# Reassigning PSUM banks for the shared-expert output and the slot-to-expert lookup in the routed FFN

A Trainium2 kernel in raw Bass, reviewed for correctness before it was run.

## The reference

~~~python
import numpy as np
import jax
import jax.numpy as jnp
def _softmax(x, axis=-1):
    return jax.nn.softmax(x, axis=axis)
def _gelu(x):
    return jax.nn.gelu(x, approximate=True)
def _silu(x):
    return jax.nn.silu(x)
def _sigmoid(x):
    return jax.nn.sigmoid(x)
def _layernorm(x, axis=-1, eps=1e-05):
    m = jnp.mean(x, axis=axis, keepdims=True)
    v = jnp.var(x, axis=axis, keepdims=True)
    return (x - m) / jnp.sqrt(v + eps)
def _scatter_add(tgt, idx, src, axis=0):
    return tgt.at[idx].add(src)
def _segment_sum(src, seg, n):
    return jax.ops.segment_sum(src, seg, n)
kernel_name = 'mk_macaron_d1_jaxref_r8_19df3a'
def setup_inputs(seed: int=0):
    np.random.seed(seed)
    _w = jnp.asarray
    def _L0_attn_setup():
        import jax, jax.numpy as jnp
        import numpy as np
        EMBED = 256
        HEADS = 16
        HEAD_DIM = EMBED // HEADS
        CHUNK = 128
        BASE = 10000.0
        EPS = 1e-06
        def _alibi_log_decay(h):
            slopes = 2.0 ** (-8.0 * (jnp.arange(h, dtype=jnp.float32) + 1.0) / h)
            return -slopes
        def _lrpe_rotate(x):
            b, n, h, d = x.shape
            half = d // 2
            theta = BASE ** (-2.0 * jnp.arange(half, dtype=jnp.float32) / d)
            ang = jnp.arange(n, dtype=jnp.float32)[:, None] * theta[None, :]
            cos = jnp.cos(ang)[None, :, None, :]
            sin = jnp.sin(ang)[None, :, None, :]
            x1, x2 = (x[..., :half], x[..., half:])
            return jnp.concatenate([x1 * cos - x2 * sin, x1 * sin + x2 * cos], axis=-1)
        def _lightning_attn(q, k, v, log_lam):
            b, n, h, d = q.shape
            C = CHUNK
            nc = n // C
            qc = q.reshape(b, nc, C, h, d).transpose(1, 0, 2, 3, 4)
            kc = k.reshape(b, nc, C, h, d).transpose(1, 0, 2, 3, 4)
            vc = v.reshape(b, nc, C, h, d).transpose(1, 0, 2, 3, 4)
            i = jnp.arange(C, dtype=jnp.float32)
            diff = i[:, None] - i[None, :]
            D = jnp.where(diff[None] >= 0, jnp.exp(log_lam[:, None, None] * diff[None]), 0.0)
            decay_q = jnp.exp(log_lam[None, :] * (i[:, None] + 1.0))
            decay_k = jnp.exp(log_lam[None, :] * (C - 1.0 - i[:, None]))
            lam_C = jnp.exp(log_lam * C)
            def step(S, qkv):
                qi, ki, vi = qkv
                scores = jnp.einsum('bthd,bshd->bhts', qi, ki) * D[None]
                o_intra = jnp.einsum('bhts,bshd->bthd', scores, vi)
                o_inter = jnp.einsum('bthd,bhde->bthe', qi * decay_q[None, :, :, None], S)
                S_new = lam_C[None, :, None, None] * S + jnp.einsum('bshd,bshe->bhde', ki * decay_k[None, :, :, None], vi)
                return (S_new, o_intra + o_inter)
            S0 = jnp.zeros((b, h, d, d), q.dtype)
            _, o = jax.lax.scan(step, S0, (qc, kc, vc))
            return o.transpose(1, 0, 2, 3, 4).reshape(b, n, h, d)
        def _gated_group_rmsnorm(o, gate, weight):
            b, n, d = o.shape
            x = o * jax.nn.sigmoid(gate)
            xg = x.reshape(b, n, HEADS, HEAD_DIM)
            ms = jnp.mean(xg * xg, axis=-1, keepdims=True)
            xg = xg * jax.lax.rsqrt(ms + EPS)
            return xg.reshape(b, n, d) * weight
        key = jax.random.key(seed)
        ks = jax.random.split(key, 8)
        b, n, d = (2, 256, EMBED)
        std = 0.02
        return {'x': jax.random.normal(ks[0], (b, n, d), jnp.float32), 'Wq': jax.random.normal(ks[1], (d, d), jnp.float32) * std, 'Wk': jax.random.normal(ks[2], (d, d), jnp.float32) * std, 'Wv': jax.random.normal(ks[3], (d, d), jnp.float32) * std, 'Wo': jax.random.normal(ks[4], (d, d), jnp.float32) * std, 'Wg1': jax.random.normal(ks[5], (d, HEAD_DIM), jnp.float32) * std, 'Wg2': jax.random.normal(ks[6], (HEAD_DIM, d), jnp.float32) * std, 'norm_weight': jnp.ones((d,), jnp.float32)}
    _L0_attn_in = _L0_attn_setup()
    def _L0_ffn_setup():
        import jax, jax.numpy as jnp
        import numpy as np
        N_GROUP = 8
        TOPK_GROUP = 3
        TOP_K = 6
        ROUTED_SCALE = 1.0
        key = jax.random.key(seed)
        ks = jax.random.split(key, 8)
        B, S, H, I, E = (2, 256, 256, 128, 32)
        SI = 2 * I
        s = 0.02
        return {'hidden_states': jax.random.normal(ks[0], (B, S, H), jnp.float32), 'gate_weight': jax.random.normal(ks[1], (E, H), jnp.float32) * s, 'w1': jax.random.normal(ks[2], (E, I, H), jnp.float32) * s, 'w2': jax.random.normal(ks[3], (E, H, I), jnp.float32) * s, 'w3': jax.random.normal(ks[4], (E, I, H), jnp.float32) * s, 'sw1': jax.random.normal(ks[5], (SI, H), jnp.float32) * s, 'sw2': jax.random.normal(ks[6], (H, SI), jnp.float32) * s, 'sw3': jax.random.normal(ks[7], (SI, H), jnp.float32) * s}
    _L0_ffn_in = _L0_ffn_setup()
    _d = {'L0_attn_x': _L0_attn_in['x'], 'L0_attn_Wq': _L0_attn_in['Wq'], 'L0_attn_Wk': _L0_attn_in['Wk'], 'L0_attn_Wv': _L0_attn_in['Wv'], 'L0_attn_Wo': _L0_attn_in['Wo'], 'L0_attn_Wg1': _L0_attn_in['Wg1'], 'L0_attn_Wg2': _L0_attn_in['Wg2'], 'L0_attn_norm_weight': _L0_attn_in['norm_weight'], 'L0_ffn_gate_weight': _L0_ffn_in['gate_weight'], 'L0_ffn_w1': _L0_ffn_in['w1'], 'L0_ffn_w2': _L0_ffn_in['w2'], 'L0_ffn_w3': _L0_ffn_in['w3'], 'L0_ffn_sw1': _L0_ffn_in['sw1'], 'L0_ffn_sw2': _L0_ffn_in['sw2'], 'L0_ffn_sw3': _L0_ffn_in['sw3']}
    _x0 = _d['L0_attn_x']
    _d['L0_attn_x'] = jax.random.normal(jax.random.fold_in(jax.random.key(seed), 1), (2, 1024, 256), dtype=_x0.dtype)
    del _x0
    return _d
def reference(L0_attn_x, L0_attn_Wq, L0_attn_Wk, L0_attn_Wv, L0_attn_Wo, L0_attn_Wg1, L0_attn_Wg2, L0_attn_norm_weight, L0_ffn_gate_weight, L0_ffn_w1, L0_ffn_w2, L0_ffn_w3, L0_ffn_sw1, L0_ffn_sw2, L0_ffn_sw3):
    def _L0_attn_ref(x, Wq, Wk, Wv, Wo, Wg1, Wg2, norm_weight):
        import jax, jax.numpy as jnp
        import numpy as np
        EMBED = 256
        HEADS = 16
        HEAD_DIM = EMBED // HEADS
        CHUNK = 128
        BASE = 10000.0
        EPS = 1e-06
        def _alibi_log_decay(h):
            slopes = 2.0 ** (-8.0 * (jnp.arange(h, dtype=jnp.float32) + 1.0) / h)
            return -slopes
        def _lrpe_rotate(x):
            b, n, h, d = x.shape
            half = d // 2
            theta = BASE ** (-2.0 * jnp.arange(half, dtype=jnp.float32) / d)
            ang = jnp.arange(n, dtype=jnp.float32)[:, None] * theta[None, :]
            cos = jnp.cos(ang)[None, :, None, :]
            sin = jnp.sin(ang)[None, :, None, :]
            x1, x2 = (x[..., :half], x[..., half:])
            return jnp.concatenate([x1 * cos - x2 * sin, x1 * sin + x2 * cos], axis=-1)
        def _lightning_attn(q, k, v, log_lam):
            b, n, h, d = q.shape
            C = CHUNK
            nc = n // C
            qc = q.reshape(b, nc, C, h, d).transpose(1, 0, 2, 3, 4)
            kc = k.reshape(b, nc, C, h, d).transpose(1, 0, 2, 3, 4)
            vc = v.reshape(b, nc, C, h, d).transpose(1, 0, 2, 3, 4)
            i = jnp.arange(C, dtype=jnp.float32)
            diff = i[:, None] - i[None, :]
            D = jnp.where(diff[None] >= 0, jnp.exp(log_lam[:, None, None] * diff[None]), 0.0)
            decay_q = jnp.exp(log_lam[None, :] * (i[:, None] + 1.0))
            decay_k = jnp.exp(log_lam[None, :] * (C - 1.0 - i[:, None]))
            lam_C = jnp.exp(log_lam * C)
            def step(S, qkv):
                qi, ki, vi = qkv
                scores = jnp.einsum('bthd,bshd->bhts', qi, ki) * D[None]
                o_intra = jnp.einsum('bhts,bshd->bthd', scores, vi)
                o_inter = jnp.einsum('bthd,bhde->bthe', qi * decay_q[None, :, :, None], S)
                S_new = lam_C[None, :, None, None] * S + jnp.einsum('bshd,bshe->bhde', ki * decay_k[None, :, :, None], vi)
                return (S_new, o_intra + o_inter)
            S0 = jnp.zeros((b, h, d, d), q.dtype)
            _, o = jax.lax.scan(step, S0, (qc, kc, vc))
            return o.transpose(1, 0, 2, 3, 4).reshape(b, n, h, d)
        def _gated_group_rmsnorm(o, gate, weight):
            b, n, d = o.shape
            x = o * jax.nn.sigmoid(gate)
            xg = x.reshape(b, n, HEADS, HEAD_DIM)
            ms = jnp.mean(xg * xg, axis=-1, keepdims=True)
            xg = xg * jax.lax.rsqrt(ms + EPS)
            return xg.reshape(b, n, d) * weight
        b, n, d = x.shape
        q = (x @ Wq).reshape(b, n, HEADS, HEAD_DIM)
        k = (x @ Wk).reshape(b, n, HEADS, HEAD_DIM)
        v = (x @ Wv).reshape(b, n, HEADS, HEAD_DIM)
        q = jax.nn.silu(q)
        k = jax.nn.silu(k)
        q = _lrpe_rotate(q)
        k = _lrpe_rotate(k)
        log_lam = _alibi_log_decay(HEADS)
        o = _lightning_attn(q, k, v, log_lam).reshape(b, n, d)
        gate = x @ Wg1 @ Wg2
        o = _gated_group_rmsnorm(o, gate, norm_weight)
        return o @ Wo
    def _L0_ffn_ref(hidden_states, gate_weight, w1, w2, w3, sw1, sw2, sw3):
        import jax, jax.numpy as jnp
        import numpy as np
        N_GROUP = 8
        TOPK_GROUP = 3
        TOP_K = 6
        ROUTED_SCALE = 1.0
        B, S, H = hidden_states.shape
        x = hidden_states.reshape(-1, H)
        T = x.shape[0]
        E = gate_weight.shape[0]
        logits = x.astype(jnp.float32) @ gate_weight.astype(jnp.float32).T
        scores = jax.nn.softmax(logits, axis=-1)
        per_group = E // N_GROUP
        group_scores = scores.reshape(T, N_GROUP, per_group).max(axis=-1)
        _, group_idx = jax.lax.top_k(group_scores, TOPK_GROUP)
        group_mask = jax.nn.one_hot(group_idx, N_GROUP, dtype=scores.dtype).sum(axis=1)
        score_mask = jnp.repeat(group_mask, per_group, axis=1)
        tmp_scores = jnp.where(score_mask > 0, scores, 0.0)
        topk_weight, topk_idx = jax.lax.top_k(tmp_scores, TOP_K)
        topk_weight = topk_weight / (topk_weight.sum(axis=-1, keepdims=True) + 1e-20)
        topk_weight = topk_weight * ROUTED_SCALE
        combine = jnp.zeros((T, E), scores.dtype).at[jnp.arange(T)[:, None], topk_idx].add(topk_weight)
        def body(acc, ws):
            ew1, ew2, ew3, ce = ws
            h = jax.nn.silu(x @ ew1.T) * (x @ ew3.T)
            return (acc + ce[:, None] * (h @ ew2.T), None)
        y, _ = jax.lax.scan(body, jnp.zeros_like(x), (w1, w2, w3, combine.T))
        shared = jax.nn.silu(x @ sw1.T) * (x @ sw3.T) @ sw2.T
        return (y + shared).reshape(B, S, H)
    x = L0_attn_x
    x = x + 0.5 * _L0_ffn_ref(_layernorm(x, axis=-1), L0_ffn_gate_weight, L0_ffn_w1, L0_ffn_w2, L0_ffn_w3, L0_ffn_sw1, L0_ffn_sw2, L0_ffn_sw3)
    x = x + _L0_attn_ref(_layernorm(x, axis=-1), L0_attn_Wq, L0_attn_Wk, L0_attn_Wv, L0_attn_Wo, L0_attn_Wg1, L0_attn_Wg2, L0_attn_norm_weight)
    x = x + 0.5 * _L0_ffn_ref(_layernorm(x, axis=-1), L0_ffn_gate_weight, L0_ffn_w1, L0_ffn_w2, L0_ffn_w3, L0_ffn_sw1, L0_ffn_sw2, L0_ffn_sw3)
    return x
_drawn_inputs = setup_inputs
def setup_inputs(seed=0):
    import zlib
    import numpy as np
    out = dict(_drawn_inputs(seed))
    spreads = {'L0_attn_norm_weight': (1.0, 0.2)}
    factors = {'L0_attn_Wg1': 8.0,
     'L0_attn_Wg2': 8.0,
     'L0_ffn_gate_weight': 8.0,
     'L0_ffn_w1': 8.0,
     'L0_ffn_w2': 8.0,
     'L0_ffn_w3': 8.0,
     'L0_ffn_sw1': 3.466,
     'L0_ffn_sw2': 3.456,
     'L0_ffn_sw3': 3.446}
    for name, (base, spread) in spreads.items():
        noise = np.random.default_rng([zlib.crc32(name.encode()), seed]).standard_normal(out[name].shape)
        drawn = base * np.exp(spread * noise) if base else spread * noise
        out[name] = jnp.asarray(drawn.astype(out[name].dtype))
    for name, factor in factors.items():
        out[name] = (out[name] * factor).astype(out[name].dtype)
    return out
~~~

## The kernel before

This version failed with a data race:

~~~text
PsumBankConflict: PSUM bank conflict (core 0): PE WRITE(bank0) and the earlier Activation READ(bank0) both use PSUM bank 0, partitions 0-31, and nothing orders them: the earlier instruction is Activation instruction #45 and engine PE is only synchronized with Activation instructions through #44. Two engines may not access one 2048-byte PSUM bank within the same 32-partition quadrant at the same time, reads included and whether or not their bytes overlap (here partitions 0-127 on Activation and 0-127 on PE): the bank is one single-ported RAM per partition and the hardware does not arbitrate. On trn2 the NEFF runs to completion and NRT reports TRAINIUM_NC_ERROR_TYPE_PSUM_COLLISION (NRT_EXEC_COMPLETED_WITH_ERR, code 1004), a colliding read can return corrupted data and a colliding Activation or DVE write is mostly dropped; measured for every pairing of a PE write, an Activation read or write and a DVE read or write in one block, clean across quadrants and across banks. Order the two with a semaphore wait, or put them on different banks. (neuron-cc's scheduler fences such pairs, in a pass concourse does not run; Tile serializes the accesses to each PSUM bank.)
Prior Instruction I-704 : ACT Activation wait:S[s_y_0]>=4 out=[dt.float32@back_0_set+768:[[4096, 128], [1, 256]]] in=[dt.float32@bank0_set+256:[[512, 128], [1, 256]], 0, 0.5, 0] func=ActivationFunctionType.Identity  update:S[s_yc_0]++1
[cut]
~~~

Parts that the change does not touch are left out, as marked.

~~~python
import numpy as np
import concourse.bass as bass
from concourse import mybir
from contextlib import ExitStack
F32 = mybir.dt.float32
F16 = mybir.dt.float16
I32 = mybir.dt.int32
ALU = mybir.AluOpType
ACT = mybir.ActivationFunctionType
AX = mybir.AxisListType
P = 128
B, N, H = 2, 1024, 256
T = B * N
NT = T // P
KC = H // P
E, I = 32, 128
NG, TOPG, TOPK = 8, 3, 6
EG = E // NG
SI = 256
HEADS, HD = 16, 16
HC = P // HD
CH = N // P
ST = (T * TOPK + E * (P - 1)) // P
ST += ST % 2
NQ = ST // 2
LN_EPS, RMS_EPS = 1e-5, 1e-6
WE = KC * 2 * I
WG = EG * WE
RX = 8
AHEAD = 4
RY = 2
KEEP = 2
PADG, PADE = 2 * NG - TOPG, E + 8 - TOPK
TB, KS = 512, SI // P
QKV = 3 * H
SLOT = 48
SPARE = 32
ROOT = 10
RB = 2
# ... lines 40 to 47 left out
CONST, CONST_W = constant_layout()
OWN, OWN_W = CONST["odd"][0], CONST_W - CONST["odd"][0]
def begun(value):
    return not isinstance(value, int) or value > 0
def last_of(value, most):
    return min(value, most) if isinstance(value, int) else value
def hold(eng, sem, value, held):
# ... lines 55 to 70 left out
def program(nc, x_in, w13_in, w2_in, gate_in, sw13_in, sw2_in, wqkv_in, wg1_in, wg2_in, wo_in, nw_in,
            const_in, turn_in, out, table, y_table):
    ctx = ExitStack()
    with ctx:
        def sb(name, shape, dt=F32):
            return ctx.enter_context(nc.sbuf_tensor(name, shape, dt))
        def sem(name):
            return ctx.enter_context(nc.semaphore(name))
        bank = [ctx.enter_context(nc.psum_tensor(f"bank{i}", [P, 512], F32)) for i in range(8)]
# ... lines 80 to 84 left out
        def c(name, a=0, b=None):
            o, w = CONST[name]
            return const[:, o + a:o + (w if b is None else b)]
        ident = c("ident")
        s_c, s_big, s_shared = sem("s_c"), sem("s_big"), sem("s_shared")
        s_held, s_half = sem("s_held"), sem("s_half")
# ... lines 91 to 107 left out
        N_BIG = NG + NG // 2
# ... lines 109 to 111 left out
        def ffn(f):
            with ExitStack() as mem:
                combine, share = (mem.enter_context(nc.sbuf_tensor(f"{n}_{f}", [P, NT * TOPK], dt))
# ... lines 115 to 118 left out
        def moe(f, combine, share):
            with ExitStack() as mem:
                def sb(name, shape, dt=F32):
                    return mem.enter_context(nc.sbuf_tensor(f"{name}_{f}", shape, dt))
                def sem(name):
                    return ctx.enter_context(nc.semaphore(f"{name}_{f}"))
                E16, G16, W6 = NT * E, NT * NG, NT * TOPK
                xnT, sw13, sw2 = sb("xnT", [P, KC * T]), sb("sw13", [P, KC * 2 * SI]), sb("sw2", [P, KS * H])
                back = sb("back", [P, (KEEP if f else 1) * NT * H])
                xn = ysh = back[:, 0:NT * H]
                area = sb("area", [P, RX * 2 * H])
                rows = [area[:, u * 2 * H:(u + 1) * 2 * H] for u in range(RX)]
# ... lines 131 to 135 left out
                else:
                    y = [sb(f"ey{u}", [P, 4 * H]) for u in range(RY)]
                    s1, gTs = w13[:, 0:KS * TB], [w13[:, (u + 1) * KS * TB:(u + 2) * KS * TB] for u in range(2)]
                slots, which = sb("slots", [P, ST], I32), sb("which", [P, ST], I32)
                last_of_column = sb("lastcol", [P, 1], I32)
                top = sb("top", [P, NT * 8])
                place, wts, equal = (back[:, NT * H + k * E16:NT * H + (k + 1) * E16] if f else sb(n, [P, E16])
                                     for k, n in enumerate(("place", "wts", "equal")))
                st, mv, rs = (sb(n, [P, NT * w]) for n, w in (("st", 6), ("mv", 2), ("rs", 1)))
                red, red2 = sb("red", [P, NT]), sb("red2", [P, NT])
                start, end, few = sb("start", [P, E]), sb("end", [P, E]), sb("few", [P, E])
                ones, own, most = (back[:, NT * H + 4 * E16 + k * P:NT * H + 4 * E16 + (k + 1) * P] if f else sb(n, [P, P])
                                   for k, n in enumerate(("ones", "own", "most")))
                low, first_token = sb("low", [P, NG - TOPG]), sb("first_token", [P, 1])
                inti, intj = sb("inti", [P, W6], I32), sb("intj", [P, W6], I32)
                msk16 = back[:, NT * H + 3 * E16:NT * H + 3 * E16 + E16 // 2].bitcast(F16) if f else sb("msk16", [P, E16], F16)
                before16, ones16 = sb("before16", [P, P], F16), sb("ones16", [P, P], F16)
                lo16, hi16 = sb("lo16", [P, W6], F16), sb("hi16", [P, W6], F16)
                parts, taken = [], 0
                for width in (NT * PADG, NT * PADG, NT * PADE, NT * PADE, 384, 384, 384, 384, 384):
                    parts.append(area[:, taken:taken + width])
                    taken += width
                assert taken <= RX * 2 * H
                group, group_out, val, val_out = parts[0:4]
                iota6, *hots = [a.bitcast(F16) for a in parts[4:]]
                oh, ohh = hots[0:2], hots[2:4]
                s_var, s_rstd, s_xn, s_tr, s_xt, s_lg, s_st = (
                    sem(n) for n in ("s_var", "s_rstd", "s_xn", "s_tr", "s_xt", "s_lg", "s_st"))
                s_low, s_six, s_d, s_e = sem("s_low"), sem("s_six"), sem("s_d"), sem("s_e")
                s_chosen, s_tot, s_pos, s_oh, s_ohh, s_ohs, s_idx = (
                    sem(n) for n in ("s_chosen", "s_tot", "s_pos", "s_oh", "s_ohh", "s_ohs", "s_idx"))
                s_own, s_which, s_slots, s_known = sem("s_own"), sem("s_which"), sem("s_slots"), sem("s_known")
                s_h, s_si, s_g, s_y, s_yc = (sem(n) for n in ("s_h", "s_si", "s_g", "s_y", "s_yc"))
                if f == 1:
                    s_back = [sem(f"s_back{k}") for k in range(TOPK - 1)]
                    s_last = [sem(f"s_last{q}") for q in range(4)]
                    s_there, s_add, s_out = sem("s_there"), sem("s_add"), sem("s_out")
                bT, bPos, bL, bIdx, bS, bYs = bank[0:2], bank[1], bank[2], bank[3], bank[4:8], bank[0]
                bX, bH, bG, bY = bank[0:2], bank[2:4], bank[4:6], bank[6:8]
                done = f * NQ
                def v3(ap, k):
                    return ap.rearrange("p (t k) -> p t k", k=k)
                def wide(ap, k):
                    return ap.unsqueeze(2).broadcast_to([P, ap.shape[1], k])
                def part(u, m):
                    return bH[u % 2][:, :].rearrange("p (a m i) -> p a m i", m=2, i=I)[:, :, m, :]
                def two(ap):
                    return ap.rearrange("p (a i) -> p a i", i=I)
                with nc.Block() as block:
                    @block.sync
                    def _(sp):
                        if f == 0:
                            load_small(sp)
                        sp.dma_start(sw13[:, :], sw13_in).then_inc(s_shared, 16)
                        sp.dma_start(sw2[:, :], sw2_in).then_inc(s_shared, 16)
                        tables = table.rearrange("(q t p) h -> q p t h", q=4, p=P)
                        for q in range(4):
                            sp.wait_ge(s_xn, (q + 1) * NT // 4)
                            sp.dma_start(tables[q], xn[:, q * NT // 4 * H:(q + 1) * NT // 4 * H].rearrange(
# ... lines 195 to 197 left out
                        with sp.Fori(0, NQ // 2 // RY) as it:
                            for u in range(RY):
                                m = it * RY + u
                                sp.wait_ge(e_y, done + m * 2 + 2)
                                sp.dma_start(y_table.rearrange("(p t) h -> p t h", t=ST)[:, bass.ds(m * 4, 4), :],
                                             y[u].rearrange("p (t h) -> p t h", h=H)).then_inc(s_yst[u], 16)
                                if f == 1:
# ... lines 205 to 218 left out
                    def _(pool):
# ... lines 220 to 222 left out
                        def sentinels():
                            for k in range(NG - TOPG):
# ... lines 225 to 227 left out
                                if k < PADE - E:
                                    last = nc.gpsimd.memset(v3(val, PADE)[:, :, E + k:E + k + 1], value)
                            nc.gpsimd.memset(ones[:, :], 1.0)
                            nc.gpsimd.memset(most[:, :], 0.0)
                            nc.gpsimd.memset(ones16[:, :], 1.0).then_inc(s_low, 1)
                        if f == 0:
# ... lines 234 to 250 left out
                        def stored(k):
                            end = pool.value_load(last_of_column[k:k + 1, 0:1], min_val=1, max_val=ST)
                            hold(pool, s_there, end + 4, s_held)
                        if f == 1:
                            pool.wait_ge(s_known, 2)
                            for n in range(TOPK):
                                k = TOPK - 1 - n
# ... lines 258 to 268 left out
                    def _(act):
                        if f == 0:
                            act.wait_ge(s_half, 1)
                            nc.scalar.activation(start[:, 0:1], half[:, 0:1], ACT.Silu)
                        act.wait_ge(s_c, 32)
                        nc.scalar.mul(first_token[:, :], c("token", 0, 1), float(P))
                        nc.scalar.copy(before16[:, :], c("before"))
                        nc.scalar.copy(v3(iota6, TOPK), wide(c("iota"), TOPK)).then_inc(s_six, 1)
                        for i in range(NT):
                            act.wait_ge(s_tr, i + 1)
                            nc.scalar.copy(xnT[:, :].rearrange("p (c t) -> p c t", c=KC)[:, :, i * P:(i + 1) * P],
                                           bT[i % 2][:, 0:H].rearrange("p (c t) -> p c t", c=KC)).then_inc(s_xt, 1)
                        def silu(it):
                            act.wait_ge(s_h, it + 1)
                            if it:
                                act.wait_ge(s_g, it)
                            bank_of = bS if f == 0 else bank[0:4]
                            for k in range(KS):
                                last = nc.scalar.activation(s1[:, k * TB:(k + 1) * TB], bank_of[k][:, :], ACT.Silu)
                            last.then_inc(s_si, 1)
                        def output_shared(i):
                            act.wait_ge(s_y, i + 1)
                            if i == 0:
                                act.wait_ge(s_st, 64)
                            nc.scalar.mul(ysh[:, i * H:(i + 1) * H], bYs[:, i % 2 * H:(i % 2 + 1) * H], 0.5).then_inc(s_yc, 1)
                        def exponentials():
                            act.wait_ge(s_d, 1)
                            nc.scalar.activation(wts[:, :], equal[:, :], ACT.Exp).then_inc(s_e, 1)
                        def numbered(i):
                            act.wait_ge(s_oh, i + 1)
                            nc.scalar.activation(oh[i % 2], oh[i % 2], ACT.Copy, scale=c("token", i, i + 1)).then_inc(s_ohs, 1)
                        if f == 0:
                            silu(0)
                        exponentials()
                        for i in range(NT):
                            numbered(i)
                            if f == 0 and i == 2:
                                silu(1)
                            if f == 0 and i >= 6 and i % 3 == 0:
                                output_shared(i // 3 - 2)
                        if f == 0:
                            silu(2)
                            for i in range(4, 8):
                                output_shared(i)
                            silu(3)
                            for i in range(8, 16):
# ... lines 315 to 327 left out
                        def turn_of(turn, first=False):
                            for u in range(RX):
# ... lines 330 to 332 left out
                                elif not first:
                                    output(turn * RX + u - 2, RX + u - 2, turn - 1)
                        turn_of(0, first=True)
                        with act.Fori(1, NQ // RX) as it:
                            turn_of(it)
# ... lines 338 to 343 left out
                    def _(dve):
# ... lines 345 to 358 left out
                        for i in range(0, NT, 2):
# ... lines 360 to 363 left out
                            norm(i + 1)
                        lg = bL[:, 0:E16]
                        def found(out, val, n, pad, k):
                            for i in range(NT):
                                last = nc.vector.max(top[:, 8 * i:8 * i + 8], val[:, pad * i:pad * i + n])
                            ch(last)
                            ch(nc.vector.tensor_copy(v3(top[:, :], 8)[:, :, k:8],
# ... lines 371 to 378 left out
                        dve.wait_ge(s_low, 1)
                        ch(nc.vector.tensor_reduce(v3(group, PADG)[:, :, 0:NG], by_group(lg), AX.X, ALU.max))
                        found(group_out, group, NG, PADG, TOPG)
                        ch(nc.vector.tensor_scalar(group_out, group_out, -3e38, None, ALU.add))
# ... lines 383 to 386 left out
                        nc.vector.tensor_scalar(v3(msk16[:, :], E), v3(val_out, PADE)[:, :, 0:E], 3e38, None, ALU.is_equal
                                                ).then_inc(s_chosen, 1)
                        ch(nc.vector.tensor_reduce(red[:, :], v3(lg, E), AX.X, ALU.max))
                        nc.vector.tensor_tensor(v3(equal[:, :], E), v3(lg, E), wide(red[:, :], E), ALU.subtract
                                                ).then_inc(s_d, 1)
                        def product(it):
                            dve.wait_ge(s_si, it + 1)
                            if it > 1:
                                dve.wait_ge(s_y, (it - 1) * (4 if f == 0 else 2))
                            bank_of = bS if f == 0 else bank[0:4]
                            for k in range(KS):
                                last = nc.vector.tensor_tensor(gTs[it % 2][:, k * TB:(k + 1) * TB], s1[:, k * TB:(k + 1) * TB],
                                                               bank_of[KS + k][:, :], ALU.mult)
                            last.then_inc(s_g, 1)
                        dve.wait_ge(s_tot, 1)
                        ch(nc.vector.tensor_scalar(inti[:, 0:E], bIdx[:, 0:E], float(P - 1), None, ALU.add))
                        ch(nc.vector.tensor_scalar(inti[:, 0:E], inti[:, 0:E], -P, None, ALU.bitwise_and))
                        ch(nc.vector.tensor_tensor_scan(end[:, :], ones[:, 0:E], inti[:, 0:E], 0.0, ALU.mult, ALU.add))
                        ch(nc.vector.scalar_tensor_tensor(start[:, :], end[:, :], 1.0, inti[:, 0:E], ALU.add, ALU.subtract))
                        if f == 0:
                            product(0)
                        dve.wait_ge(s_pos, 1)
                        ch(nc.vector.tensor_tensor(v3(place[:, :], E), v3(bPos[:, 0:E16], E),
                                                   start[:, :].unsqueeze(1).broadcast_to([P, NT, E]), ALU.add))
                        ch(nc.vector.tensor_tensor(place[:, :], place[:, :], msk16[:, :], ALU.mult))
                        for i in range(NT):
                            last = nc.vector.max(top[:, 8 * i:8 * i + 8], place[:, E * i:E * (i + 1)])
                        ch(last)
                        ch(nc.vector.tensor_scalar(v3(inti[:, :], TOPK), v3(top[:, :], 8)[:, :, 0:TOPK], -1.0, None, ALU.add))
# ... lines 416 to 424 left out
                                                               digit[:, at].unsqueeze(1).broadcast_to([P, P, TOPK]), ALU.is_equal)
                                if digit is lo16:
                                    last.then_inc(s_oh, 1)
                            last.then_inc(s_ohh, 1)
                        dve.wait_ge(s_six, 1)
                        for i in range(NT):
                            ones_of(i)
                            if i == 0:
                                nc.vector.scalar_tensor_tensor(combine[:, :], lo16[:, :], float(ST), hi16[:, :], ALU.mult, ALU.add)
                            if f == 0 and i == 3:
                                product(1)
                        ch(nc.vector.tensor_scalar(few[:, :], end[:, :], first_token[:, :], None, ALU.is_le))
                        ch(nc.vector.tensor_reduce(red[:, 0:1], few[:, :], AX.X, ALU.add))
                        ch(nc.vector.tensor_scalar(red[:, 0:1], red[:, 0:1], float(E - 1), None, ALU.min))
                        nc.vector.tensor_scalar(own[:, :], ident, red[:, 0:1], None, ALU.mult).then_inc(s_own, 1)
                        dve.wait_ge(s_idx, NT)
                        nc.vector.tensor_copy(slots[:, :], bIdx[:, 0:ST]).then_inc(s_slots, 1)
                        if f == 1:
                            nc.vector.tensor_reduce(most[:, 0:TOPK], top[:, :].rearrange("p (t k) -> p k t", k=8)[:, 0:TOPK, :],
                                                    AX.X, ALU.max).then_inc(s_own, 1)
                        dve.wait_ge(s_which, 1)
                        nc.vector.tensor_copy(which[:, :], bL[:, 0:ST]).then_inc(s_known, 1)
                        if f == 0:
                            product(2)
                            product(3)
                        else:
                            dve.wait_ge(s_which, 2)
                            ch(nc.vector.tensor_reduce(red[:, 0:1], bL[:, ST:ST + P], AX.X, ALU.max))
                            ch(nc.vector.tensor_scalar(inti[:, 0:1], red[:, 0:1], -1.0, None, ALU.add))
                            ch(nc.vector.tensor_scalar(inti[:, 0:1], inti[:, 0:1], 7, None, ALU.arith_shift_right))
                            nc.vector.tensor_scalar(last_of_column[:, :], inti[:, 0:1], 1, None, ALU.add).then_inc(s_known, 1)
                        def copy_in(q, u):
                            dve.wait_ge(e_xp, done + q + 1)
                            if begun(q - 1):
                                dve.wait_ge(e_h, done + q - 1)
                            nc.vector.tensor_copy(xt[u % 2][:, :], bX[u % 2][:, :]).then_inc(e_xt, 1)
                        def multiply(q, u):
                            dve.wait_ge(e_s, done + q + 1)
                            if begun(q - 1):
                                dve.wait_ge(e_gp, done + q - 1)
                            nc.vector.tensor_tensor(two(eg[u % 2][:, :]), two(es[u % 2][:, :]), part(u, 1), ALU.mult
                                                    ).then_inc(e_g, 1)
                        def copy_mid(q, u):
                            dve.wait_ge(e_gp, done + q + 1)
                            if begun(q - 1):
                                dve.wait_ge(e_yp, done + q - 1)
                            nc.vector.tensor_copy(egT[u % 2][:, :], bG[u % 2][:, 0:2 * P]).then_inc(e_gt, 1)
                        def weights():
                            dve.wait_ge(s_e, 1)
                            ch(nc.vector.tensor_reduce(red2[:, :], v3(wts[:, :], E), AX.X, ALU.add))
                            ch(nc.vector.tensor_tensor(wts[:, :], wts[:, :], msk16[:, :], ALU.mult))
                            ch(nc.vector.tensor_reduce(red[:, :], v3(wts[:, :], E), AX.X, ALU.add))
                            ch(nc.vector.scalar_tensor_tensor(red[:, :], red2[:, :], 1e-20, red[:, :], ALU.mult, ALU.add))
                            ch(nc.vector.reciprocal(red[:, :], red[:, :]))
                            ch(nc.vector.tensor_scalar(red[:, :], red[:, :], 0.5, None, ALU.mult))
                            ch(nc.vector.tensor_tensor(v3(wts[:, :], E), v3(wts[:, :], E), wide(red[:, :], E), ALU.mult))
                        def shares(k):
                            ch(nc.vector.tensor_tensor(v3(equal[:, :], E), v3(place[:, :], E),
                                                       v3(top[:, :], 8)[:, :, k:k + 1].broadcast_to([P, NT, E]), ALU.is_equal))
                            ch(nc.vector.tensor_tensor(equal[:, :], equal[:, :], wts[:, :], ALU.mult))
                            ch(nc.vector.tensor_reduce(v3(share[:, :], TOPK)[:, :, k], v3(equal[:, :], E), AX.X, ALU.add))
                        def add_shared(v):
                            at = slice(v * 2 * H, (v + 1) * 2 * H)
                            if f == 0:
                                dve.wait_ge(s_yc, NT)
                                nc.vector.tensor_tensor(x[:, at], x[:, at], ysh[:, at], ALU.add)
                            else:
                                dve.wait_ge(s_y, v + 1)
                                nc.vector.scalar_tensor_tensor(x[:, at], bank[4 + v % 4][:, :], 0.5, x[:, at], ALU.mult, ALU.add
                                                               ).then_inc(s_yc, 1)
                        def turn_of(turn, first=False, final=False):
                            for u in range(RX):
# ... lines 497 to 508 left out
                        def add_rows(n):
                            k = TOPK - 1 - n
                            for i in range(NT):
# ... lines 512 to 518 left out
                                if n > 1:
                                    dve.wait_ge(s_yc, 2 * n - 2)
                                nc.vector.scalar_tensor_tensor(
                                    x[:, i * H:(i + 1) * H], back[:, at:at + H], share[:, i * TOPK + k:i * TOPK + k + 1],
                                    x[:, i * H:(i + 1) * H], ALU.mult, ALU.add).then_inc(s_add, 1)
                        copy_in(0, 0)
                        turn_of(0, first=True)
                        with dve.Fori(1, NQ // RX - 1) as it:
                            turn_of(it)
                        turn_of(NQ // RX - 1, final=True)
                        copy_mid(NQ - 1, RX - 1)
                        if f == 1:
                            for n in range(TOPK):
# ... lines 532 to 534 left out
                                if 1 <= n < 5:
                                    dve.wait_ge(s_add, (n + 1) * NT)
                                    add_shared(2 * n - 2)
                                    add_shared(2 * n - 1)
                    @block.tensor
                    def _(pe):
                        def transpose_tile(i):
# ... lines 542 to 544 left out
                            for k in range(KC):
                                last = nc.tensor.transpose(bT[i % 2][:, k * P:(k + 1) * P],
                                                           xn[:, i * H + k * P:i * H + (k + 1) * P], ident)
                            last.then_inc(s_tr, 1)
                        def logits(i):
                            pe.wait_ge(s_xt, i + 1)
                            for k in range(KC):
                                last = nc.tensor.matmul(bL[:, i * E:(i + 1) * E], xnT[:, k * T + i * P:k * T + (i + 1) * P],
                                                        gate[:, k * E:(k + 1) * E],
                                                        start=(k == 0), stop=(k == KC - 1))
                            last.then_inc(s_lg, 1)
                        def shared_in(it):
                            if it == 0:
                                pe.wait_ge(s_shared, (f + 1) * 32)
                            else:
                                pe.wait_ge(s_g, it)
                            bank_of = bS if f == 0 else bank[0:4]
                            for m in range(2 * KS):
                                for k in range(KC):
                                    last = nc.tensor.matmul(
                                        bank_of[m][:, :], sw13[:, k * 2 * SI + m * P:k * 2 * SI + (m + 1) * P],
                                        xnT[:, k * T + it * TB:k * T + (it + 1) * TB],
                                        start=(k == 0), stop=(k == KC - 1))
                            last.then_inc(s_h, 1)
                        def out_of(i, to):
                            for k in range(KS):
                                last = nc.tensor.matmul(to, gTs[i // 4 % 2][:, k * TB + i % 4 * P:k * TB + (i % 4 + 1) * P],
                                                        sw2[:, k * H:(k + 1) * H],
                                                        start=(k == 0), stop=(k == KS - 1))
                            return last
                        def shared_out(i):
                            pe.wait_ge(s_g, i // 4 + 1)
                            if i > 1:
                                pe.wait_ge(s_yc, i - 1)
                            out_of(i, bYs[:, i % 2 * H:(i % 2 + 1) * H]).then_inc(s_y, 1)
                        def ranks():
                            pe.wait_ge(s_chosen, 1)
                            pe.wait_ge(s_low, 1)
                            pe.wait_ge(s_six, 1)
                            for j in range(NT):
                                last = nc.tensor.matmul(bIdx[:, 0:E], ones16[:, :], msk16[:, j * E:(j + 1) * E],
                                                        start=(j == 0), stop=(j == NT - 1))
                            last.then_inc(s_tot, 1)
                            nc.tensor.matmul(bPos[:, 0:E16], before16[:, :], msk16[:, :],
                                             start=True, stop=False, skip_group_check=True)
                            for j in range(NT - 1):
                                cols = msk16[:, j * E:(j + 1) * E]
                                last = nc.tensor.matmul(v3(bPos[:, (j + 1) * E:E16], E), ones16[:, :],
                                                        cols.unsqueeze(1).broadcast_to([P, NT - 1 - j, E]),
                                                        start=False, stop=(j == NT - 2), skip_group_check=True)
                            last.then_inc(s_pos, 1)
                        def tokens_of_slots(i):
                            pe.wait_ge(s_ohh, i + 1)
                            pe.wait_ge(s_ohs, i + 1)
                            for k in range(TOPK):
                                last = nc.tensor.matmul(
                                    bIdx[:, 0:ST], v3(oh[i % 2], TOPK)[:, :, k], v3(ohh[i % 2], TOPK)[:, 0:ST, k],
                                    start=(i == 0 and k == 0), stop=(i == NT - 1 and k == TOPK - 1))
                            last.then_inc(s_idx, 1)
                        pe.wait_ge(s_c, 32)
                        transpose_tile(0)
                        for i in range(NT):
                            if i + 1 < NT:
                                transpose_tile(i + 1)
                            logits(i)
                        if f == 0:
                            shared_in(0)
                        ranks()
                        if f == 0:
                            shared_in(1)
                        for i in range(NT):
                            tokens_of_slots(i)
                            if f == 0 and i >= 5 and i % 3 == 2:
                                shared_out(i // 3 - 1)
                        pe.wait_ge(s_own, 1)
                        nc.tensor.matmul(bL[:, 0:ST], ones[:, 0:P], own[:, 0:ST], start=True, stop=True).then_inc(s_which, 1)
                        if f == 1:
                            pe.wait_ge(s_own, 2)
                            nc.tensor.transpose(bL[:, ST:ST + P], most[:, :], ident).then_inc(s_which, 1)
                        else:
                            shared_in(2)
                            for i in range(4, 8):
                                shared_out(i)
                            shared_in(3)
                            for i in range(8, 16):
                                shared_out(i)
                            pe.wait_ge(s_yc, NT)
                        def experts_of(t, n):
                            _, values = nc.values_load_multi_w_load_instructions(
                                which[0:1, bass.ds(t, n)], engines=[mybir.EngineType.PE], min_val=0, max_val=E - 1,
                                skip_runtime_bounds_check_because="at most the last expert")
                            return list(values)
                        def transpose_in(q, u, turn):
                            pe.wait_ge(s_rows[u], (f * (NQ // RX) + turn + 1) * 32)
                            if begun(q - 1):
                                pe.wait_ge(e_xt, done + q - 1)
                            for a in range(2):
                                for k in range(KC):
                                    last = nc.tensor.transpose(bX[u % 2][:, a * H + k * P:a * H + (k + 1) * P],
                                                               rows[u][:, a * H + k * P:a * H + (k + 1) * P], ident)
                            last.then_inc(e_xp, 1)
                        def up(q, u, expert):
# ... lines 647 to 649 left out
                            for a in range(2):
                                for k in range(KC):
                                    last = nc.tensor.matmul(
                                        bH[u % 2][:, a * 2 * I:(a + 1) * 2 * I],
                                        xt[u % 2][:, a * H + k * P:a * H + (k + 1) * P],
# ... lines 655 to 657 left out
                        def transpose_mid(q, u):
# ... lines 659 to 661 left out
                            for a in range(2):
                                last = nc.tensor.transpose(bG[u % 2][:, a * P:(a + 1) * P], eg[u % 2][:, a * I:(a + 1) * I], ident)
                            last.then_inc(e_gp, 1)
                        def down(q, u, expert):
# ... lines 666 to 668 left out
                            for a in range(2):
                                last = nc.tensor.matmul(bY[u % 2][:, a * H:(a + 1) * H], egT[u % 2][:, a * I:(a + 1) * I],
                                                        w2[:, bass.ds(expert[a] * H, H)], start=True, stop=True)
                            last.then_inc(e_yp, 1)
                        def turn_of(turn, first=False, final=False):
# ... lines 674 to 688 left out
                            return known
                        pe.wait_ge(s_known, 1 + f)
                        transpose_in(0, 0, 0)
                        if f == 0:
                            pe.wait_ge(s_big, N_BIG * 16)
                        turn_of(0, first=True)
                        with pe.Fori(1, NQ // RX - 1) as it:
                            turn_of(it)
                        known = turn_of(NQ // RX - 1, final=True)
                        transpose_mid(NQ - 1, RX - 1)
                        down(NQ - 2, RX - 2, [known[2 * RX - 4], known[2 * RX - 3]])
                        down(NQ - 1, RX - 1, [known[2 * RX - 2], known[2 * RX - 1]])
                        if f == 1:
                            def results(v):
# ... lines 703 to 705 left out
                                else:
                                    pe.wait_ge(s_yc, v - 3)
                                for a in range(2):
                                    last = out_of(2 * v + a, bank[4 + v % 4][:, a * H:(a + 1) * H])
                                last.then_inc(s_y, 1)
                            shared_in(0)
                            for it in range(1, T // TB):
# ... lines 713 to 717 left out
        def attention(combine, share):
            with ExitStack() as mem:
                def sb(name, shape, dt=F32):
                    return mem.enter_context(nc.sbuf_tensor(f"{name}_a", shape, dt))
                def pair(name, width, rows=P):
                    return [sb(f"{name}{b}", [rows, width]) for b in range(B)]
                def sem(name):
                    return ctx.enter_context(nc.semaphore(f"a_{name}"))
# ... lines 726 to 762 left out
                STEPS = range(-5, NT + 2)
# ... lines 764 to 767 left out
                with nc.Block() as block:
                    @block.sync
                    def _(sp):
# ... lines 771 to 774 left out
                        for n in range(CH):
# ... lines 776 to 778 left out
                            elif n == 1:
                                sp.dma_start(own[:, :], const_in[:, OWN:]).then_inc(own_ok, 16)
                            sp.dma_start(turn[n % 2][:, :], turn_in[:, n * 4 * H:(n + 1) * 4 * H]).then_inc(turn_ok[n % 2], 16)
                    @block.gpsimd
# ... lines 783 to 1153 left out
def constants():
# ... lines 1155 to 1158 left out
    values = {
        "ident": np.eye(P), "before": (p[:, None] < p[None, :]), "iota": np.tile(p, (P, 1)),
# ... lines 1161 to 1186 left out
def kernel(**inputs):
# ... lines 1188 to 1210 left out
    args = [nc.dram_tensor("in_" + k, v.shape, F32, kind="ExternalInput").ap() for k, v in arrays.items()]
    args.append(nc.dram_tensor("out_x", (T, H), F32, kind="ExternalOutput").ap())
    args.append(nc.dram_tensor("token_table", (T, H), F32, kind="Internal").ap())
    args.append(nc.dram_tensor("slot_table", (ST * P, H), F32, kind="Internal").ap())
# ... lines 1215 to 1218 left out
~~~

## The change

The shared-expert output is double-buffered so that PE can compute one 128-token tile while ScalarE scales and evacuates the previous one. This version gives the two buffers a bank each, `bYs = (bank[0], bank[2])`, so that the PE write and the Activation read never share a bank. Bank 2 also held the slot-to-expert lookup, so that lookup and the transposed maxima of the second FFN move to bank 1 (`bPos`), which is free once the ranks have been read.

~~~diff
--- before.py
+++ after.py
@@ -169,9 +169,9 @@
                 if f == 1:
                     s_back = [sem(f"s_back{k}") for k in range(TOPK - 1)]
                     s_last = [sem(f"s_last{q}") for q in range(4)]
                     s_there, s_add, s_out = sem("s_there"), sem("s_add"), sem("s_out")
-                bT, bPos, bL, bIdx, bS, bYs = bank[0:2], bank[1], bank[2], bank[3], bank[4:8], bank[0]
+                bT, bPos, bL, bIdx, bS, bYs = bank[0:2], bank[1], bank[2], bank[3], bank[4:8], (bank[0], bank[2])
                 bX, bH, bG, bY = bank[0:2], bank[2:4], bank[4:6], bank[6:8]
                 done = f * NQ
                 def v3(ap, k):
                     return ap.rearrange("p (t k) -> p t k", k=k)
@@ -289,9 +289,9 @@
                         def output_shared(i):
                             act.wait_ge(s_y, i + 1)
                             if i == 0:
                                 act.wait_ge(s_st, 64)
-                            nc.scalar.mul(ysh[:, i * H:(i + 1) * H], bYs[:, i % 2 * H:(i % 2 + 1) * H], 0.5).then_inc(s_yc, 1)
+                            nc.scalar.mul(ysh[:, i * H:(i + 1) * H], bYs[i % 2][:, 0:H], 0.5).then_inc(s_yc, 1)
                         def exponentials():
                             act.wait_ge(s_d, 1)
                             nc.scalar.activation(wts[:, :], equal[:, :], ACT.Exp).then_inc(s_e, 1)
                         def numbered(i):
@@ -442,15 +442,15 @@
                         if f == 1:
                             nc.vector.tensor_reduce(most[:, 0:TOPK], top[:, :].rearrange("p (t k) -> p k t", k=8)[:, 0:TOPK, :],
                                                     AX.X, ALU.max).then_inc(s_own, 1)
                         dve.wait_ge(s_which, 1)
-                        nc.vector.tensor_copy(which[:, :], bL[:, 0:ST]).then_inc(s_known, 1)
+                        nc.vector.tensor_copy(which[:, :], bPos[:, 0:ST]).then_inc(s_known, 1)
                         if f == 0:
                             product(2)
                             product(3)
                         else:
                             dve.wait_ge(s_which, 2)
-                            ch(nc.vector.tensor_reduce(red[:, 0:1], bL[:, ST:ST + P], AX.X, ALU.max))
+                            ch(nc.vector.tensor_reduce(red[:, 0:1], bPos[:, ST:ST + P], AX.X, ALU.max))
                             ch(nc.vector.tensor_scalar(inti[:, 0:1], red[:, 0:1], -1.0, None, ALU.add))
                             ch(nc.vector.tensor_scalar(inti[:, 0:1], inti[:, 0:1], 7, None, ALU.arith_shift_right))
                             nc.vector.tensor_scalar(last_of_column[:, :], inti[:, 0:1], 1, None, ALU.add).then_inc(s_known, 1)
                         def copy_in(q, u):
@@ -575,9 +575,9 @@
                         def shared_out(i):
                             pe.wait_ge(s_g, i // 4 + 1)
                             if i > 1:
                                 pe.wait_ge(s_yc, i - 1)
-                            out_of(i, bYs[:, i % 2 * H:(i % 2 + 1) * H]).then_inc(s_y, 1)
+                            out_of(i, bYs[i % 2][:, 0:H]).then_inc(s_y, 1)
                         def ranks():
                             pe.wait_ge(s_chosen, 1)
                             pe.wait_ge(s_low, 1)
                             pe.wait_ge(s_six, 1)
@@ -616,12 +616,12 @@
                             tokens_of_slots(i)
                             if f == 0 and i >= 5 and i % 3 == 2:
                                 shared_out(i // 3 - 1)
                         pe.wait_ge(s_own, 1)
-                        nc.tensor.matmul(bL[:, 0:ST], ones[:, 0:P], own[:, 0:ST], start=True, stop=True).then_inc(s_which, 1)
+                        nc.tensor.matmul(bPos[:, 0:ST], ones[:, 0:P], own[:, 0:ST], start=True, stop=True).then_inc(s_which, 1)
                         if f == 1:
                             pe.wait_ge(s_own, 2)
-                            nc.tensor.transpose(bL[:, ST:ST + P], most[:, :], ident).then_inc(s_which, 1)
+                            nc.tensor.transpose(bPos[:, ST:ST + P], most[:, :], ident).then_inc(s_which, 1)
                         else:
                             shared_in(2)
                             for i in range(4, 8):
                                 shared_out(i)
~~~

## The check

The check is the build for the chip, then a run in the instruction-level simulator with its race detector on. The run must end, and the outputs must be finite and agree with the reference within bounds. The ways it can end:

A. it passes
B. a data race: two accesses to the same memory (SBUF, PSUM or DRAM) that nothing orders, a PSUM bank conflict among them
C. a semaphore race: a wait that different increments can meet, or an increment or clear that is not ordered with a wait and can change what the wait sees
D. deadlock or hang: instructions wait on each other for ever, whether the build finds the cycle, the simulator stops, or the run times out
E. NaN or inf turns up in an output or on the way
F. wrong values: finite, but they differ from the reference by more than the check allows
G. a read of memory that was never written or still holds another tile's data, or an access out of bounds
H. the build refuses the kernel: no space, an operand or instruction that the hardware rules do not allow, or a check of the builder such as low-precision accumulation
I. the chip stops the program with an error

## The review, before the run

**Shared output, f = 0 (the changed part).** `shared_out(i)` writes `bYs[i % 2][:, 0:H]` and `output_shared(i)` reads the same bank after `act.wait_ge(s_y, i + 1)`. Before tile i, PE waits `s_yc >= i - 1`, so the read of tile i-2, the last user of that bank, is finished. Tile i-1 is in the other bank. The reported conflict is closed.

**First use of the two banks.**
- Bank 0 last held transposes read by ScalarE. `logits(15)` waited for `s_xt >= 16`, so they are drained.
- Bank 2 holds all 16×32 = 512 logits. `shared_out(1)` comes after `tokens_of_slots(8)`, which waits on `s_ohh`. VectorE raises that well after its last read of `lg`, the subtraction into `equal`. Safe.

**Bank 1, f = 0.** The ranks are read into `place` before `s_own` is raised, and PE waits `s_own >= 1` before the lookup matmul. The lookup's reader raises `s_known`, and PE waits `s_known >= 1` before `transpose_in(0, 0, 0)`. The shared work in between uses banks 0, 2 and 4-7. `pe.wait_ge(s_yc, NT)` protects banks 0 and 2 before the routed experts. Safe.

**Bank 1, f = 1 (least trusted).** ST = 128, so the lookup uses columns 0:128 and the transposed maxima use 128:256 of the same 2 KiB bank.

PE runs:
- `matmul(bPos[:, 0:ST], ...)`, which makes `s_which` 1
- `pe.wait_ge(s_own, 2)`
- `transpose(bPos[:, ST:ST + P], most, ident)`, which makes `s_which` 2

VectorE runs:
- `own`, which makes `s_own` 1
- the `slots` copy
- the reduction into `most`, which makes `s_own` 2
- `dve.wait_ge(s_which, 1)`
- `tensor_copy(which[:, :], bPos[:, 0:ST])`, which makes `s_known` 1

The increment that releases the transpose comes from the `most` reduction, which precedes the `which` copy. PE does not wait on `s_known` until after the transpose. VectorE's wait for `s_which >= 1` orders it only after the matmul. So the PE write of columns 128:256 and the VectorE read of columns 0:128 have no order in either direction.

They are also close in time. PE already has `s_own` 1 and finishes the lookup early, so both engines are released by the end of the `most` reduction. Both cover partitions 0-127. The Trainium skill's PSUM page says that two engines on one bank and quadrant collide even at disjoint columns, and that the hardware does not arbitrate.

The same pair existed before the change on bank 2. The earlier run stopped in the first FFN, so it never got this far. The change carried the pair to bank 1 without ordering or splitting it. Placing the transpose in another idle bank, or a PE wait for `s_known >= 1` before it, would close it.

**Other checks.**
- Routed experts: `copy_in`, `multiply` and `copy_mid` alternate banks by q parity, with counts offset by `done`. Nothing here changed.
- `shared_in(it)` waits `s_g >= it`. That covers VectorE's reads directly and ScalarE's through `s_si`.
- f = 1 tail: `results(v)` waits `s_yc >= v - 3`, which matches four banks in rotation.
- Semaphores: the change adds no wait or increment, so it opens no new cycle. PE gets `s_own` before VectorE waits for `s_which`.
- Shapes: `bYs[i % 2][:, 0:H]` is 256 fp32 columns and fits a bank. `ST + P` = 256 also fits.
- Numerics: arithmetic is unchanged. The transpose's clearing of written-bits in bank 1 does not touch the lookup's data.
- Attention is mostly cut and unverified for bank sharing. A fault there would most likely be of the same kind.

Chances: A 6%, B 87%, C 1%, D 2%, E 0.5%, F 2%, G 0.5%, H 0.5%, I 0.5%.

Forecast: B

## The result

The version failed with a data race.

~~~text
PsumBankConflict: PSUM bank conflict (core 0): DVE READ(bank1) and the earlier PE WRITE(bank1) both use PSUM bank 1, partitions 0-31, and nothing orders them: the earlier instruction is PE instruction #2149 and engine DVE is only synchronized with PE instructions through #2148. Two engines may not access one 2048-byte PSUM bank within the same 32-partition quadrant at the same time, reads included and whether or not their bytes overlap (here partitions 0-127 on PE and 0-127 on DVE): the bank is one single-ported RAM per partition and the hardware does not arbitrate. On trn2 the NEFF runs to completion and NRT reports TRAINIUM_NC_ERROR_TYPE_PSUM_COLLISION (NRT_EXEC_COMPLETED_WITH_ERR, code 1004), a colliding read can return corrupted data and a colliding Activation or DVE write is mostly dropped; measured for every pairing of a PE write, an Activation read or write and a DVE read or write in one block, clean across quadrants and across banks. Order the two with a semaphore wait, or put them on different banks. (neuron-cc's scheduler fences such pairs, in a pass concourse does not run; Tile serializes the accesses to each PSUM bank.)
Prior Instruction I-9215 :  PE Matmult wait:S[s_own_1]>=2 out=[dt.float32@bank1_set+128:[[512, 128], [1, 128]]] in=[dt.float32@const_set:[[400, 128], [1, 128]], dt.float32@back_1_set+6400:[[8192, 128], [1, 128]]] start_tensor_calc=True stop_tensor_calc=True is_transpose=True tile_size=(128, 128) tile_position=(0, 0)  update:S[s_which_1]++1
Current Instruction I-8263 : DVE TensorCopy wait:S[s_which_1]>=1 out=[dt.int32@which_1_set:[[128, 128], [1, 128]]] in=[dt.float32@bank1_set:[[512, 128], [1, 128]]]  update:S[s_known_1]++1
~~~

## The repair

A later version passed the same check. Against the failing version:

~~~diff
--- before.py
+++ after.py
@@ -443,19 +443,19 @@
                             nc.vector.tensor_reduce(most[:, 0:TOPK], top[:, :].rearrange("p (t k) -> p k t", k=8)[:, 0:TOPK, :],
                                                     AX.X, ALU.max).then_inc(s_own, 1)
                         dve.wait_ge(s_which, 1)
                         nc.vector.tensor_copy(which[:, :], bPos[:, 0:ST]).then_inc(s_known, 1)
                         if f == 0:
                             product(2)
                             product(3)
                         else:
                             dve.wait_ge(s_which, 2)
-                            ch(nc.vector.tensor_reduce(red[:, 0:1], bPos[:, ST:ST + P], AX.X, ALU.max))
+                            ch(nc.vector.tensor_reduce(red[:, 0:1], bank[0][:, 0:P], AX.X, ALU.max))
                             ch(nc.vector.tensor_scalar(inti[:, 0:1], red[:, 0:1], -1.0, None, ALU.add))
                             ch(nc.vector.tensor_scalar(inti[:, 0:1], inti[:, 0:1], 7, None, ALU.arith_shift_right))
                             nc.vector.tensor_scalar(last_of_column[:, :], inti[:, 0:1], 1, None, ALU.add).then_inc(s_known, 1)
                         def copy_in(q, u):
                             dve.wait_ge(e_xp, done + q + 1)
                             if begun(q - 1):
                                 dve.wait_ge(e_h, done + q - 1)
                             nc.vector.tensor_copy(xt[u % 2][:, :], bX[u % 2][:, :]).then_inc(e_xt, 1)
                         def multiply(q, u):
@@ -614,19 +614,19 @@
                             shared_in(1)
                         for i in range(NT):
                             tokens_of_slots(i)
                             if f == 0 and i >= 5 and i % 3 == 2:
                                 shared_out(i // 3 - 1)
                         pe.wait_ge(s_own, 1)
                         nc.tensor.matmul(bPos[:, 0:ST], ones[:, 0:P], own[:, 0:ST], start=True, stop=True).then_inc(s_which, 1)
                         if f == 1:
                             pe.wait_ge(s_own, 2)
-                            nc.tensor.transpose(bPos[:, ST:ST + P], most[:, :], ident).then_inc(s_which, 1)
+                            nc.tensor.transpose(bank[0][:, 0:P], most[:, :], ident).then_inc(s_which, 1)
                         else:
                             shared_in(2)
                             for i in range(4, 8):
                                 shared_out(i)
                             shared_in(3)
                             for i in range(8, 16):
                                 shared_out(i)
                             pe.wait_ge(s_yc, NT)
                         def experts_of(t, n):
~~~

## Which parts matter

Each of these was run through the same check:

- only the part of the repair at lines 452 to 452 (from `ch(nc.vector.tensor_reduce(red[:, 0:1], bPos[:, ST:ST + P], AX.X, ALU.`) of the failing version: failed with a data race, as before
- only the part of the repair at lines 623 to 623 (from `nc.tensor.transpose(bPos[:, ST:ST + P], most[:, :], ident).then_inc(s_`) of the failing version: failed with a data race ("RaceCondition: Single-core race (core 0) / READ(slot_table) without proper synchronization with prior op WRITE(slot_table) that updates s_yst1 to 448, but this READ only waited on s_yst1 >= 432. Both are SDMA packets (numbered per (queue, engine) ring, over the whole run, in the order their producers registered them): prior is packets on HWDGE queue of SP (qSPDynamicHW) engines 0,1,2,3,4,5,6,7,8,9,10,11,12,13,14,15 (#99 on engine 0); current is packet #379 on SWDGE queue 0 (qPoolDynamic) engine 2: different DMA queues, and nothing but a waited semaphore ")

## Why

**The fault.** In the second FFN two results share PSUM bank 1, and the reader of the first has no order with the writer of the second.

- PE writes columns 0:128 with `nc.tensor.matmul(bPos[:, 0:ST], ones[:, 0:P], own[:, 0:ST], start=True, stop=True).then_inc(s_which, 1)`.
- PE then waits `pe.wait_ge(s_own, 2)` and writes columns 128:256 with `nc.tensor.transpose(bPos[:, ST:ST + P], most[:, :], ident).then_inc(s_which, 1)`.
- VectorE waits `dve.wait_ge(s_which, 1)` and reads columns 0:128 with `nc.vector.tensor_copy(which[:, :], bPos[:, 0:ST]).then_inc(s_known, 1)`.

`s_which` at 1 proves only that the lookup matmul is done. `s_own` reaches 2 at the reduction into `most`, which VectorE issues before the copy. So the transpose may start before, during or after the copy, and PE next waits for `s_known` only after the transpose.

The message shows this pair. The earlier instruction is the PE transpose, with `wait:S[s_own_1]>=2` and `bank1_set+128`. The current one is the VectorE copy, with `wait:S[s_which_1]>=1` and `bank1_set`. VectorE is synchronized through PE #2148 and the transpose is #2149. That #2148 is the lookup matmul is inferred from code order. The columns do not overlap, but the rule goes by bank and quadrant, and both cover partitions 0-127.

**Where it came from.** The version before held the same pair in `bL`, bank 2, with the same waits. Its run stopped earlier, in the first FFN (`back_0_set`). The change moved the pair to bank 1 with its order unchanged. The `bYs` lines have no part in this failure.

**The repair.** Line 623 sends the transpose to `bank[0][:, 0:P]`, so the copy and the transpose no longer meet in one bank. Line 452 makes the maxima's reader follow.

The runs of parts separate the two. With line 452 alone the transpose still writes bank 1, and the run fails as before. So the conflicting read is the copy into `which`, and moving the other read does nothing for it.

With line 623 alone the run reports a different race. A SWDGE read of `slot_table` waited only for `s_yst1 >= 432`, where the prior write raises it to 448. In that version the reduction still reads `bPos[:, ST:ST + P]`, which no longer receives the maxima and keeps older bank contents. `last_of_column` comes from that reduction and sets the wait in `hold(pool, s_there, end + 4, s_held)`. A value that is too small there would let the gather start too soon. That fits the message, but the value is not printed and the code that raises `s_there` is left out.

So line 623 removes the bank conflict, and line 452 is needed for the moved data to be read. Together they are a cure.

- Bank 0 is free at that point: `logits(i)` waited `pe.wait_ge(s_xt, i + 1)` up to 16, so ScalarE has read every transposed tile.
- Its next writer, `transpose_in(0, 0, 0)`, comes after `pe.wait_ge(s_known, 1 + f)`. In the second FFN that needs 2, and VectorE gives the second increment after the reduction.

A PE wait for `s_known >= 1` before the transpose, with both results left in bank 1, should also order the pair. It closes no cycle, because the copy needs only the earlier matmul. Not run.

**Not settled.** The evidence does not show what the line-623-only version would have computed.

## On a chip

It can do harm on a chip: the Trainium skill's PSUM page measured a TensorE write against a VectorE read in one bank and quadrant, at disjoint columns too, as raising `PSUM_COLLISION` (status 1004), with the colliding reader mostly getting wrong data. Here the reader fills `which`, and PE loads expert numbers from it with the runtime bounds check skipped. Whether the two accesses would overlap in time on a chip is not shown by any run.

## The review in hindsight

The review was right in letter and in place. The step that decided it was to ask what each wait proves: `s_which >= 1` covers only the matmul, and "The increment that releases the transpose comes from the `most` reduction, which precedes the `which` copy." It then applied the bank rule although the columns differ.

It also looked past the edited lines. It noticed that the pair had stood in bank 2 before, and that the earlier run ended in the first FFN, so that run had not vouched for it. Its proposal to place the transpose in another idle bank is what the repair does. It did not add that the reduction has to move with it, which the run of line 623 alone makes plain; that does not touch the forecast. No real flaw.

## What to carry to other kernels

When results move to another PSUM bank, list every reader and writer of that bank by bank and quadrant, not by columns, and find the wait that orders each pair of accesses by two different engines. A wait for the first of two increments says nothing about the write behind the second. A run that stopped at one conflict has not checked the later code, so a pair carried over unchanged still needs its own check. When a writer moves to another bank, move its reader as well.
